# A change to a kernel

A Trainium2 kernel in raw Bass. Each change is traced through the code before it is run; then its result is given, and at the end why.

## The inputs

From the reference program:

~~~python
kernel_name = 'mk_audio_tower_d2_tok_audfeat768_r4_2b9d48'
~~~

The reference program's inputs, by name, type and shape:

~~~text
x: float32 [64, 256, 192]
L0_tok_w: float32 [192, 192]
L0_attn_time_decay: float32 [192]
L0_attn_time_first: float32 [192]
L0_attn_time_mix_k: float32 [1, 1, 192]
L0_attn_time_mix_v: float32 [1, 1, 192]
L0_attn_time_mix_r: float32 [1, 1, 192]
L0_attn_Wk: float32 [192, 192]
L0_attn_Wv: float32 [192, 192]
L0_attn_Wr: float32 [192, 192]
L0_attn_Wo: float32 [192, 192]
L0_ffn_in_weight: float32 [768, 192]
L0_ffn_in_bias: float32 [768]
L0_ffn_out_weight: float32 [768, 192]
L1_attn_Wq: float32 [192, 192]
L1_attn_Wk: float32 [192, 192]
L1_attn_bk: float32 [192]
L1_attn_Wv: float32 [192, 192]
L1_attn_bv: float32 [192]
L1_attn_gq: float32 [192]
L1_attn_gk: float32 [192]
L1_attn_Wo: float32 [192, 192]
L1_attn_bo: float32 [192]
L1_ffn_router_w: float32 [8, 192]
L1_ffn_w1: float32 [8, 192, 768]
L1_ffn_b1: float32 [8, 768]
L1_ffn_w2: float32 [8, 768, 192]
L1_ffn_b2: float32 [8, 192]
~~~

## The kernel

This version passes the check below. Parts that the changes do not touch are left out, as marked.

~~~python
from contextlib import ExitStack
import concourse.bass as bass
from concourse import mybir
ALU = mybir.AluOpType
ACT = mybir.ActivationFunctionType
AX = mybir.AxisListType
F32 = mybir.dt.float32
F32R = mybir.dt.float32r
BF16 = mybir.dt.bfloat16
U32 = mybir.dt.uint32
I32 = mybir.dt.int32
P = 128
# ... lines 13 to 20 left out
    def link(self, ins, alone=None):
        self.n += 1
        ins.then_inc(self.sem, 1)
        self.engine.wait_ge(self.sem, self.base + self.n)
        if alone:
            alone(self.engine)
    def end(self):
        assert self.n == self.per_round, (self.n, self.per_round)
def build_tower(nc, a, out):
    NB, T2, C = a["x"].shape
    T = T2 // 2
    F = a["L0_ffn_upT"].shape[1]
    E = a["L1_ffn_routerT"].shape[1]
    HEADS, HD = 12, C // 12
    KC, CL = 2, C - P
    G = 4
    NG = NB // G
    N = G * T
    SEG, M = G + G // 2, N + N // 2
    SIDES = ((slice(0, G), slice(0, N)), (slice(G, SEG), slice(N, M)))
    FM = F // P
    HJ, HC = 4, HEADS // 4
    ET = 512
    ES = ET // P
    REGION = NB * T + ET
    NF, EH = NB * T * 2 // ET, ET // 2
    NT = NF + E - 1
    MAXT = NB * T // ET
    EARLY = 4
    NFU, NU = NF - EARLY, NT - EARLY
# ... lines 51 to 53 left out
    ROW = INFO + C + CL
    assert T == P and N == 512 and 2 * CL == P and NT > 2 * LB and EARLY == LB
    seen = N * (NG - 1)
    assert 2 * seen >= E * 3 * ET and seen >= (E - 1) * ET
    rows_in = nc.dram_tensor("expert_rows_in", (E * REGION + ET, ROW), F32).ap()
    total = out.rearrange("b p c -> (b p) c")
    b1_columns = nc.dram_tensor("b1_columns", (E * P, FM), F32).ap()
    with ExitStack() as ctx:
        def sb(name, shape, dt=F32):
            return ctx.enter_context(nc.sbuf_tensor(name, shape, dt))
        ps = ctx.enter_context(nc.psum_tensor("ps", [P, 8, 512], F32))
# ... lines 65 to 68 left out
        pad_row = sb("pad_row", [1, E], I32)
# ... lines 70 to 77 left out
        w_k = sg("w_k", [P, KC, C])
        w_k_diag = sg("w_k_diag", [P, P])
        w_v = sg("w_v", [P, KC, C])
        w_v_diag = sg("w_v_diag", [P, P])
        w_r = sg("w_r", [P, KC, C])
        w_r_diag = sg("w_r_diag", [P, P])
# ... lines 84 to 93 left out
        tanh_r = sg("tanh_r", [P, M])
# ... lines 95 to 104 left out
        xr, keep = flat(1), steps(1)
        xk, take = flat(2), flat(2)
        xv, take_v = flat(3), flat(3)
        dT = flat(4)
        tanh_d = buf[5][:, 0:G * C].rearrange("p (t c) -> p t c", c=C)
        k_s = sg("k_s", [P, M])
        v_c = sg("v_c", [P, M])
        hB = sg("hB", [P, G, C])
        hnB = sg("hnB", [P, G, C])
        hTB = sg("hTB", [P, KC, N], F32R)
        hTB_lo = sg("hTB_lo", [P, KC, N], F32R)
        hC = sg("hC", [P, G, C])
        hnC = sg("hnC", [P, G, C])
# ... lines 118 to 127 left out
        hTC = sg("hTC", [P, KC, N])
        before = sg("before", [P, P], BF16)
# ... lines 130 to 133 left out
        region_off = sg("region_off", [P, G, E])
# ... lines 135 to 149 left out
        rstdB = sg("rstdB", [P, G])
        shiftB = sg("shiftB", [P, G])
# ... lines 152 to 154 left out
        rstdC = sg("rstdC", [P, G])
        shiftC = sg("shiftC", [P, G])
# ... lines 157 to 191 left out
        n_seen = sg("n_seen", [P, E])
        begun = sg("begun", [P, 2, NU])
        n_tok = sg("n_tok", [P, E])
        pad_token = sg("pad_token", [P, ES], I32)
        pad_tile = xt[:, :, 0:ROW]
# ... lines 197 to 201 left out
        at = [0, E * MAXT, 2 * E * MAXT, 3 * E * MAXT, 3 * E * MAXT + NU * 2 * E, 3 * E * MAXT + NU * 3 * E]
# ... lines 203 to 248 left out
        names = """tok_in weights_in passed gaps_zeroed ident_ready pool_consts dve_consts
            x_loaded x_diffed dT_psum dT_ready tok_psum tanh_ready
            a_stats a_rstd a_hn a_hT_psum a_hT xr_ready xk_ready xv_ready r_psum k_psum v_psum
            tanh_r_ready k_ready v_ready
            keep_arg keep_ready take_arg take_ready z_ready zexp_ready sy_ready
            oproj_psum h_kept hB_ready
            b_stats b_rstd b_hn b_hT_psum b_hT b_low up_high up_split up_psum hid_ready down_psum hC_ready
            c_stats c_rstd c_hn c_hT_psum c_hT
            res_ready qkv_psum qkv_out qk_stats qk_rstd q_norm k_norm kT_psum kT_ready qT_psum qT_ready
# ... lines 258 to 264 stand in the diff
            d_wkv d_tok d_b d_c d_r d_qk d_v d_route d_init d_table d_exp d_pick d_w2
            p_a p_b p_c p_r p_qk p_count p_tok p_init""".split()
        S = {n: ctx.enter_context(nc.semaphore(n)) for n in names}
# ... lines 268 to 272 left out
        W1_LOADS, BIAS_LOADS = 3, 2
        e_rows_in = [ctx.enter_context(nc.semaphore(f"e_rows_in{b}")) for b in range(LB)]
# ... lines 275 to 280 stand in the diff
            if isinstance(i, int):
                return [i - n if 0 <= i - n < NG else None for n in range(-1, 5)]
            return [i - n for n in range(-1, 5)]
        def rounds(engine, round_):
            for i in range(-1, 5):
                round_(i)
            with engine.Fori(5, NG - 1) as i:
# ... lines 288 to 334 left out
        def compact(bank):
            return ps[:, bank:bank + 2, :].rearrange("p b n -> p (b n)")[:, 2 * N - M:2 * N]
# ... lines 337 to 339 left out
        def _(sp):
            x_view = a["x"].rearrange("b (t two) c -> t b (two c)", two=2)
            sp.dma_start(xt[:, :, :], x_view[:, 0:G, :]).then_inc(S["x_loaded"], 16)
            for dst, src in chunked(w_tok, a["L0_tok_w"]):
                sp.dma_start(dst, src).then_inc(S["tok_in"], 16)
# ... lines 345 to 350 left out
            for dst, src in loads:
                sp.dma_start(dst, src).then_inc(S["weights_in"], 16)
            half = C // 2
# ... lines 354 to 359 left out
            for dst, src in loads[-4:]:
                sp.dma_start(dst, src, allow_slow_non_contiguous=True).then_inc(S["weights_in"], 16)
# ... lines 362 to 371 left out
            for dst, src in later:
                sp.dma_start(dst, src).then_inc(S["weights_in"], 16)
# ... lines 374 to 378 left out
            for dst, src in gaps:
                sp.dma_start(dst, src, allow_slow_non_contiguous=True).then_inc(S["weights_in"], 16)
            sp.dma_start(b1_rows, a["L1_ffn_b1"].rearrange("e (m p) -> (e m) p", p=P)).then_inc(S["b1_in"], 16)
            assert len(loads) + len(later) + len(gaps) == SP_LOADS, (len(loads), len(later), len(gaps))
            def load_x(g):
                sp.wait_ge(S["a_stats"], g)
                sp.dma_start(xt[:, :, :], x_view[:, bass.ds(g * G, G), :]).then_inc(S["x_loaded"], 16)
            total_view = total.rearrange("(b p) c -> p b c", p=T)
            def store_h(g):
                sp.wait_ge(S["hF_ready"], G * (g + 1))
                sp.dma_start(total_view[:, bass.ds(g * G, G), :], resC[:, :, :]).then_inc(S["h_stored"], 16)
# ... lines 390 to 404 left out
            keep_h(NG - 1)
            store_h(NG - 4)
            store_h(NG - 3)
            store_h(NG - 2)
# ... lines 409 to 420 stand in the diff
                    sp.wait_ge(S["e_picked"], j - LB + 1)
                    sp.wait_ge(S["e_xT_psum"], j - LB + 1)
                at = sp.value_load(tile_row[0:1, bass.ds(j, 1)], min_val=0, max_val=E * REGION)
                sp.dma_start(ex[u][:, 0:subtiles(t), :],
                             rows_in[bass.ds(at, rows_of(t)), :].rearrange("(p s) c -> p s c", s=subtiles(t)))\
# ... lines 426 to 428 left out
            def biases_of(t, e):
# ... lines 430 to 432 left out
                sp.dma_start(eb1[u][:, :], b1_columns[bass.ds(e * P, P), :]).then_inc(e_bias[u], 16)
# ... lines 434 to 437 left out
            def load_weights(t):
# ... lines 439 to 443 left out
                sp.dma_start(w1_raw[b][:, 0, :], w1[bass.ds(e * C, CH), :]).then_inc(e_w1[b], 16)
                for half in range(2):
                    sp.dma_start(w1_raw[b][half * CL:(half + 1) * CL, 1, :],
                                 w1[bass.ds(e * C + CH, CL), :]).then_inc(e_w1[b], 16)
# ... lines 448 to 457 left out
            sp.wait_ge(S["first_ready"], 1)
            sp.wait_ge(S["b1_stored"], 16)
            load_weights(early(0))
            sp.wait_ge(S["scattered"], 16 * 2 * G * (NG - 1))
# ... lines 462 to 465 left out
            load_rows(early(3))
# ... lines 467 to 473 stand in the diff
            sp.wait_ge(S["e_added"], added((0, NT - 1), 0))
        @block.tensor
        def _(pe):
# ... lines 477 to 484 left out
            def tokens_out(bank, xT, w):
# ... lines 486 to 488 left out
                def x(n, t, k):
                    at = k * N + (2 * n + t) * T
# ... lines 491 to 504 left out
            def channels_out(bank, w, w_diag, rhs):
                out, half = compact(bank), N // 2
# ... lines 507 to 516 left out
            def tokens_paired(bank, xT, w):
# ... lines 518 to 520 left out
                for n, t in tiles:
                    at = (2 * n + t) * T
                    nc.tensor.matmul(o(n, t), xT[:, at:at + T], w[:, 0, :], start=(t == 0), stop=False)
                for n, t in tiles:
                    at = N + t * T
                    last = nc.tensor.matmul(o(n, t), xT[side(n), at:at + T], w[side(n), 1, :],
                                            start=False, stop=(t == 1))
                return last
            def a_delta(g):
# ... lines 530 to 536 stand in the diff
                pe.wait_ge(S["dT_ready"], g + 1)
                if isinstance(g, int) and g == 0:
                    pe.wait_ge(S["tok_in"], 16 * KC)
                tokens_out(0, dT, w_tok).then_inc(S["tok_psum"], 1)
            def expert_biases():
                pe.wait_ge(S["b1_in"], 16)
                nc.tensor.transpose(ps[0:P, 7, 0:E * FM], b1_rows,
                                    ident[0:E * FM, 0:E * FM]).then_inc(S["b1_psum"], 1)
            def a_hidden(g):
                if isinstance(g, int) and g == 0:
                    expert_biases()
                pe.wait_ge(S["a_hn"], g + 1)
                if not isinstance(g, int) or g > 0:
# ... lines 550 to 570 stand in the diff
                    pe.wait_ge(S["tanh_ready"], ga + 1)
                tokens_paired(0, sy, w_o).then_inc(S["oproj_psum"], 1)
            def b_transposes(g):
                pe.wait_ge(S["b_hn"], g + 1)
                if not isinstance(g, int) or g > 1:
                    pe.wait_ge(S["hF_ready"], G * (g - 1))
                transposes(hnB, 2).then_inc(S["b_hT_psum"], 1)
            def c_transposes(g):
                pe.wait_ge(S["c_hn"], g + 1)
                if not isinstance(g, int) or g > 0:
                    pe.wait_ge(S["exp_ready"], 2 * G * g - 1)
                transposes(hnC, 4).then_inc(S["c_hT_psum"], 1)
# ... lines 583 to 587 left out
            def b_mlp_up(g, m):
                if isinstance(g, int) and g == 0 and m == 0:
                    pe.wait_ge(S["up_split"], 1)
                pe.wait_ge(S["b_low"], g + 1)
                if m >= 2:
                    pe.wait_ge(S["hid_ready"], FM * g + m - 1)
# ... lines 594 to 604 left out
            def b_mlp_down(g, ts):
                pe.wait_ge(S["hid_ready"], FM * g + FM)
                for t in ts:
                    for m in range(FM):
                        last = nc.tensor.matmul(ps[:, 2 + t // 2, (t % 2) * C:(t % 2 + 1) * C],
                                                hid[:, m, t * T:(t + 1) * T], w_down[:, m, :],
                                                start=(m == 0), stop=(m == FM - 1))
                if t == G - 1:
                    last.then_inc(S["down_psum"], 1)
            def c_qkv(g, ts):
                pe.wait_ge(S["c_hT"], g + 1)
                half = C + C // 2
# ... lines 617 to 622 stand in the diff
                        pe.wait_ge(S["qkv_out"], G * g + t - 1)
                    for n in range(2):
                        nc.tensor.matmul(o(t, n), hTC[:, n, t * T:(t + 1) * T], w_qkv[:, n, n, :],
                                         start=True, stop=False)
                    nc.tensor.matmul(o(t, 0)[:, C:half], ones_bf[:, :], b_qkv[:, 0:C // 2], start=False, stop=False)
# ... lines 628 to 639 left out
            def counts(groups):
                pe.wait_ge(S["base_ready"], groups)
                nc.tensor.matmul(ps[:, 7, 0:E], ones_bf[:, :], run_bf[:, :],
                                 start=True, stop=True).then_inc(S["counts_psum"], 1)
            def c_keys(g, gr):
                if gr is not None:
                    pe.wait_ge(S["slots_ready"], gr + 1)
# ... lines 647 to 653 stand in the diff
                if t == 0:
                    pe.wait_ge(S["q_norm"], g + 1)
                    pe.wait_ge(S["kT_ready"], G * g + G)
                else:
                    pe.wait_ge(S["qT_ready"], G * g + t)
                    if gb is not None:
                        pe.wait_ge(S["hC_ready"], gb + 1)
                heads_transposed(7 if t == 0 else 3, qpad, t).then_inc(S["qT_psum"], 1)
            def c_scores(g, t, half):
# ... lines 663 to 666 left out
                else:
                    pe.wait_ge(S["exp_ready"], 2 * (G * g + t - 1) + half + 1)
# ... lines 669 to 674 left out
            def c_values(g, t, gb):
                pe.wait_ge(S["vpad_ready"], G * g + t + 1)
                if t == 0 and gb is not None:
                    pe.wait_ge(S["hC_ready"], gb + 1)
# ... lines 679 to 720 left out
            def e_transposes(t):
                j, u = number(t), t[1]
                pe.wait_ge(e_rows_in[u], (t[0] + 1) * 16)
                if at_least(t, 1):
                    pe.wait_ge(S["x_low"], j)
                    pe.wait_ge(S["e_hid"], FM * (j - 1) + 4)
# ... lines 727 to 731 left out
            def e_up(t):
# ... lines 733 to 736 left out
                if at_least(t, 1):
                    pe.wait_ge(S["e_hid"], FM * j)
                for m in range(FM):
                    if m >= 4:
                        pe.wait_ge(S["e_hid"], FM * j + m - 3)
                    if m == 3 and not at_least(t, 1):
                        pe.wait_ge(S["hF_ready"], G * NG)
# ... lines 744 to 750 left out
            def e_down(t):
                j, b = number(t), t[1] % HB
                pe.wait_ge(S["e_hid"], FM * j + FM)
                pe.wait_ge(S["e_hid_low"], FM * j + FM)
# ... lines 755 to 757 left out
                else:
                    pe.wait_ge(S["counted"], 1)
                for s in range(subtiles(t)):
                    q = slice(s * P, (s + 1) * P)
                    for m in range(FM):
                        nc.tensor.matmul(ps[:, 4 + s, 0:2 * C], h_hi[b][:, m, q], w2_hl[b][:, m, :],
                                         start=(m == 0), stop=False)
# ... lines 765 to 772 stand in the diff
                if gr is not None: c_scores(gr, 3, 0)
                if gr is not None: c_project(gr, 0)
                if gr is not None: c_scores(gr, 3, 1)
                if gr is not None: c_project(gr, 1)
                if last_round(i): e_transposes(early(0))
                if gr is not None: c_values(gr, 2, gc)
                if ga is not None: a_v(ga)
# ... lines 780 to 806 left out
                if gc is not None: c_scores(gc, 0, 1)
                if gb is not None: b_mlp_down(gb, (3,))
                if ga is not None: a_project(ga, gn)
                if gc is not None: c_queries(gc, 1, gb)
                if gc is not None: c_scores(gc, 1, 0)
                if gn is not None: a_hidden(gn)
                if gc is not None: c_scores(gc, 1, 1)
# ... lines 814 to 820 stand in the diff
            pe.wait_ge(S["slots_ready"], NG)
            counts(NG)
# ... lines 823 to 832 left out
        def _(act):
            def two(bank, rows, cols):
                return ps[0:rows, bank:bank + 2, 0:cols]
            def normalise(dst, src, scale, bias, ts):
                for n, t in enumerate(ts):
                    last = nc.scalar.activation(dst(n), src(n), ACT.Identity, bias=bias[:, t:t + 1],
                                                scale=scale[:, t:t + 1])
                return last
            def ln_out(g, name, dst, src, scale, bias):
                act.wait_ge(S[f"{name}_rstd"], g + 1)
                normalise(lambda t: dst[:, t, :], lambda t: src[:, t, :], scale, bias,
                          range(G)).then_inc(S[f"{name}_hn"], 1)
            def a_out(g):
                act.wait_ge(S["a_rstd"], g + 1)
                normalise(lambda t: hnA[:, t * T:(t + 1) * T], lambda t: hA[:, t, 0:P], rstdA, shiftA, range(G))
                normalise(lambda t: hnA[:, N + t % 2 * T + t // 2 * CL:N + t % 2 * T + (t // 2 + 1) * CL],
                          lambda t: hA[:, t, P:C], rstdA, shiftA, range(G)).then_inc(S["a_hn"], 1)
# ... lines 850 to 862 left out
            def c_k_norm(g):
                act.wait_ge(S["qk_rstd"], g + 1)
                normalise(lambda t: kpad[:, t, :, 0:HD], lambda t: heads(qk[:, t, 1, :]), rstd_qk, shift_qk,
                          range(1, 2 * G, 2)).then_inc(S["k_norm"], 1)
# ... lines 867 to 870 left out
            def a_delta(g):
                act.wait_ge(S["dT_psum"], g + 1)
                nc.scalar.activation(dT.rearrange("p (k n) -> p k n", k=KC), two(0, P, N),
                                     ACT.Copy).then_inc(S["dT_ready"], 1)
            def a_scores(g):
                act.wait_ge(S["tok_psum"], g + 1)
                nc.scalar.activation(tanh_d.rearrange("p (h t) c -> p h (t c)", h=2), two(0, P, 2 * C),
                                     ACT.Tanh, scale=0.5).then_inc(S["tanh_ready"], 1)
            def expert_biases():
                act.wait_ge(S["b1_psum"], 1)
                nc.scalar.activation(b1_cols, ps[0:P, 7, 0:E * FM], ACT.Copy).then_inc(S["b1_ready"], 1)
                act.wait_ge(S["b1_ready"], 1)
                act.dma_start(b1_columns.rearrange("(e p) m -> p e m", p=P),
                              b1_cols.rearrange("p (e m) -> p e m", m=FM)).then_inc(S["b1_stored"], 16)
            def a_hidden(g):
                act.wait_ge(S["a_hT_psum"], g + 1)
# ... lines 887 to 901 stand in the diff
            def a_take_exp(g):
                act.wait_ge(S["take_arg"], g + 1)
                nc.scalar.activation(take, take, ACT.Exp).then_inc(S["take_ready"], 1)
            def a_z_exp(g):
                act.wait_ge(S["z_ready"], g + 1)
                nc.scalar.activation(z_s, z_s, ACT.Exp).then_inc(S["zexp_ready"], 1)
            def transposed(g, name, dst, bank):
                act.wait_ge(S[f"{name}_hT_psum"], g + 1)
                nc.scalar.activation(dst[:, :, :], two(bank, P, N), ACT.Copy).then_inc(S[f"{name}_hT"], 1)
            def b_gelu(g, m):
                if isinstance(g, int) and g == 0 and m == 0:
                    act.wait_ge(S["b1_stored"], 16)
                act.wait_ge(S["up_psum"], FM * g + m + 1)
                nc.scalar.activation(hid[:, m, :], ps[:, 2 + m % 2, :], ACT.Gelu,
                                     bias=b_up[:, m:m + 1]).then_inc(S["hid_ready"], 1)
            def c_qkv(g, t):
                act.wait_ge(S["qkv_psum"], G * g + t + 1)
                if not isinstance(g, int) or g > 0:
                    act.wait_ge(S["vpad_ready"], G * (g - 1) + t + 1)
                bank = 4 + 2 * (t % 2)
                nc.scalar.activation(qk[:, t, :, :], two(bank, P, C), ACT.Copy)
                nc.scalar.activation(v_s[:, t, :].rearrange("p (two c) -> p two c", two=2),
                                     ps[:, bank:bank + 2, C:C + C // 2], ACT.Copy).then_inc(S["qkv_out"], 1)
            def c_queries(g, t):
                act.wait_ge(S["qT_psum"], G * g + t + 1)
                nc.scalar.activation(qT[:, t % 2, :], queries_bank(t), ACT.Copy).then_inc(S["qT_ready"], 1)
            def c_exps(g, t, half):
                act.wait_ge(S["max_ready"], 2 * (G * g + t) + half + 1)
# ... lines 930 to 935 left out
            def c_values(g, t):
                act.wait_ge(S["oT_psum"], G * g + t + 1)
                nc.scalar.activation(oT[:, t % 2, 0, :], ps[:, 2, 0:P], ACT.Copy)
                nc.scalar.activation(oT[0:C - P, t % 2, 1, :], ps[0:C - P, 2, P:2 * P],
                                     ACT.Copy).then_inc(S["oT_ready"], 1)
            def r_twice(g):
                act.wait_ge(S["r_hn"], g + 1)
                nc.scalar.activation(hnR_twice, hnR[:, :, CH:C], ACT.Copy).then_inc(S["r_twice"], 1)
            def r_gap(g):
# ... lines 945 to 947 left out
                nc.scalar.activation(rowR[:, :, 0], gap[:, :], ACT.Tanh, scale=-0.5).then_inc(S["egap_ready"], 1)
            def e_weights(t):
                b = t[1] % HB
                act.wait_ge(e_w1[b], uses(t) * 16 * W1_LOADS)
                if at_least(t, HB):
                    act.wait_ge(S["e_up_psum"], FM * (number(t) - HB + 1))
                nc.scalar.activation(w1_hi[b][:, :, :], w1_raw[b][:, :, :], ACT.Copy).then_inc(S["w_high"], 1)
            def e_rows(t):
                b = t[1] % HB
                act.wait_ge(S["e_xT_psum"], number(t) + 1)
                if at_least(t, HB):
                    act.wait_ge(S["e_up_psum"], FM * (number(t) - HB + 1))
                nc.scalar.activation(x_hl[b][:, :, 0:rows_of(t)], ps[:, rows_bank(t):rows_bank(t) + 2, 0:rows_of(t)],
                                     ACT.Copy).then_inc(S["x_high"], 1)
            def e_gelu(t, ms=range(FM)):
                j, u, b, n = number(t), t[1], t[1] % HB, rows_of(t)
                for m in ms:
                    act.wait_ge(S["e_up_psum"], FM * j + m + 1)
# ... lines 966 to 969 left out
                    if at_least(t, 1):
                        act.wait_ge(S["e_hid_low"], FM * (j - 1) + m + 1)
# ... lines 972 to 981 stand in the diff
                if gr is not None: c_residual(gr)
                if gr is not None: c_queries(gr, 0)
                if ga is not None: a_out(ga)
                if gr is not None: c_exps(gr, 0, 0)
                if gr is not None: c_queries(gr, 1)
                if gr is not None: c_exps(gr, 0, 1)
                if ga is not None: a_hidden(ga)
# ... lines 989 to 1039 left out
            for dst, src in loads:
                act.dma_start(dst, src).then_inc(S["weights_in"], 16)
# ... lines 1042 to 1060 left out
        def _(pool):
# ... lines 1062 to 1109 left out
            def r_tokens(g):
# ... lines 1111 to 1114 left out
                if not isinstance(g, int) or g > 0:
# ... lines 1116 to 1118 left out
                tokens.link(nc.gpsimd.tensor_scalar(token_f[:, :], token_f[:, :], float(N), None, ALU.add))
                tokens.end()
# ... lines 1121 to 1128 stand in the diff
                        n = s * G + t
                        nc.gpsimd.indirect_dma_start(
                            rows_in, bass.IndirectOffsetOnAxis(ap=slot_i[:, n:n + 1], axis=0),
                            rowR[:, t, :], None).then_inc(S["scattered"], 16)
            def e_weights(t):
                b = t[1] % HB
                pool.wait_ge(S["w_high"], splits(t))
                if at_least(t, HB):
                    pool.wait_ge(S["e_up_psum"], FM * (number(t) - HB + 1))
# ... lines 1138 to 1150 left out
            def round_(i):
                _, ga, _, gc, gr, gs = stages(i)
# ... lines 1153 to 1168 left out
            pool.wait_ge(S["h_stored"], 16 * NG)
            expert_steps(pool, e_step, 1)
        @block.vector
        def _(dve):
# ... lines 1173 to 1189 left out
            def constants():
# ... lines 1191 to 1217 left out
            tok = Chain(dve, S["d_tok"], 4)
            wkv = Chain(dve, S["d_wkv"], 9)
            lns = {name: Chain(dve, S[f"d_{name}"], 1) for name in "bcr"}
# ... lines 1221 to 1227 stand in the diff
                chain.link(last, stand_alone)
                for t in range(n):
                    last = nc.vector.bn_aggr(mv[:, t, :], st[:, t, :])
                return last
            def a_delta(g):
                dve.wait_ge(S["x_loaded"], 16 * (g + 1))
                nc.vector.tensor_tensor(delta, xt[:, :, 0:C], xt[:, :, C:2 * C],
                                        ALU.subtract).then_inc(S["x_diffed"], 1)
                if isinstance(g, int) and g == 0:
                    zeros()
            def a_tokens(g):
                dve.wait_ge(S["tanh_ready"], g + 1)
                if not isinstance(g, int) or g > 0:
                    dve.wait_ge(S["h_kept"], 16 * g)
                tok.begin(g)
                tok.link(nc.vector.scalar_tensor_tensor(tanh_d, tanh_d, 1.0, delta, ALU.add, ALU.mult))
                tok.link(nc.vector.scalar_tensor_tensor(hA[:, :, :], tanh_d, 0.5, xt[:, :, C:2 * C],
# ... lines 1245 to 1257 stand in the diff
                            chan[:, mix, k:k + 1], hTA[:, segs, 0:T], ALU.mult, ALU.add)
                    last.then_inc(S[name], 1)
            keep_flat = flat(1)
            def a_exponents(g):
                dve.wait_ge(S["k_ready"], g + 1)
# ... lines 1263 to 1268 stand in the diff
                        o_s[:, cols].rearrange("p (g t) -> p g t", t=T)[:, :, 1:T],
                        chan[:, 0, k:k + 1],
# ... lines 1271 to 1273 left out
                nc.vector.tensor_tensor(take, k_s[:, :], o_s[:, 1:M + 1], ALU.subtract).then_inc(S["take_arg"], 1)
            def a_fraction_args(g):
# ... lines 1276 to 1283 left out
            def a_scan_p(g):
                wkv.begin(g, 2)
                dve.wait_ge(S["take_ready"], g + 1)
                dve.wait_ge(S["v_ready"], g + 1)
                wkv.link(nc.vector.tensor_tensor(take_v, take, v_c[:, :], ALU.mult))
                dve.wait_ge(S["keep_ready"], g + 1)
                nc.vector.tensor_tensor_scan(p_s[:, 1:M + 1], keep_flat, take_v, 0.0, ALU.mult, ALU.add)
            def a_scan_q(g):
                wkv.begin(g, 3)
                wkv.link(nc.vector.tensor_tensor_scan(q_s[:, 1:M + 1], keep_flat, take, 0.0, ALU.mult, ALU.add))
            def a_denominator(g):
                wkv.begin(g, 4)
                dve.wait_ge(S["zexp_ready"], g + 1)
                wkv.link(nc.vector.tensor_tensor(keep_flat, z_s, q_s[:, 0:M], ALU.add))
            def a_numerator(g):
                wkv.begin(g, 6)
                wkv.link(nc.vector.tensor_tensor(take_v, z_s, v_c[:, :], ALU.mult))
                wkv.link(nc.vector.tensor_tensor(take_v, take_v, p_s[:, 0:M], ALU.add))
            def a_reciprocal(g, n):
                q = M // 4
                last = nc.vector.reciprocal(keep_flat[:, n * q:(n + 1) * q], keep_flat[:, n * q:(n + 1) * q])
                if n == 3:
                    wkv.begin(g, 5)
                    wkv.link(last)
            def a_gate(g):
                dve.wait_ge(S["tanh_r_ready"], g + 1)
                wkv.begin(g, 8)
                wkv.link(nc.vector.scalar_tensor_tensor(take, tanh_r[:, :], 1.0, take_v, ALU.add, ALU.mult))
                wkv.end()
                nc.vector.tensor_tensor(sy[:, :], take, keep_flat, ALU.mult).then_inc(S["sy_ready"], 1)
            def a_residual(g):
                dve.wait_ge(S["oproj_psum"], g + 1)
                dve.wait_ge(S["h_kept"], 16 * (g + 1))
                nc.vector.scalar_tensor_tensor(
                    hB[:, :, :].rearrange("p (h t) c -> p h (t c)", h=2), ps[:, 0:2, 0:2 * C], 0.5,
                    hA_kept[:, :, :].rearrange("p (h t) c -> p h (t c)", h=2), ALU.mult,
                    ALU.add).then_inc(S["hB_ready"], 1)
# ... lines 1321 to 1325 left out
            def b_mlp_add(g, gc):
# ... lines 1327 to 1334 left out
            def b_stats(g):
                dve.wait_ge(S["hB_ready"], g + 1)
                ln_stats(g, "b", hB, statsB, mvB)
            def c_qk_stats(g):
                dve.wait_ge(S["qkv_out"], G * g + G)
                qkc.begin(g)
                statistics(qkc, lambda n: qk[:, n // 2, n % 2, :], stats_qk, mv_qk, 2 * G).then_inc(S["qk_stats"], 1)
                qkc.end()
            def up_halves():
                dve.wait_ge(S["weights_in"], 16 * N_LOADS)
                nc.vector.tensor_copy(up_hi[:, :, :], up_raw).then_inc(S["up_high"], 1)
                dve.wait_ge(S["up_high"], 1)
                nc.vector.tensor_tensor(up_lo[:, :, :], up_raw, up_hi[:, :, :].bitcast(F32),
                                        ALU.subtract).then_inc(S["up_split"], 1)
            def b_low(g):
                dve.wait_ge(S["b_hT"], g + 1)
                nc.vector.tensor_tensor(hTB_lo[:, :, :], ps[:, 2:4, :], hTB[:, :, :].bitcast(F32),
                                        ALU.subtract).then_inc(S["b_low"], 1)
            def c_keys(g, t):
                dve.wait_ge(S["kT_psum"], G * g + t + 1)
                nc.vector.tensor_tensor(kT[:, t, :].rearrange("p (c k) -> p c k", k=P),
                                        ps[:, 4 + t, 0:HC * P].rearrange("p (c k) -> p c k", k=P),
                                        gamma[:, :].rearrange("p (c o) -> p c o", o=1).to_broadcast([P, HC, P]),
                                        ALU.mult).then_inc(S["kT_ready"], 1)
            def c_max(g, t, half):
                dve.wait_ge(S["scores_psum"], 2 * (G * g + t) + half + 1)
# ... lines 1361 to 1364 left out
            def c_values(g, t):
# ... lines 1366 to 1394 left out
            def pad_fill():
                table.begin(0)
                link = table.link
# ... lines 1398 to 1408 stand in the diff
                link(nc.vector.max_index(most_i[:, :], most_n[:, :], n_seen[:, :]))
# ... lines 1410 to 1412 left out
                nc.vector.tensor_scalar(most_off[:, 0:3], tile_i[0:1, 0:3], float(ET), None, ALU.mult)
# ... lines 1414 to 1423 left out
                nc.vector.scalar_tensor_tensor(tile_row[:, 0:EARLY], expert_of[0:1, 0:EARLY], float(REGION), most_off[:, :],
                                               ALU.mult, ALU.add).then_inc(S["first_ready"], 1)
# ... lines 1426 to 1454 left out
            def r_place(g):
# ... lines 1456 to 1467 left out
                nc.vector.tensor_scalar(rowR[:, :, 1], rowR[:, :, 0], -0.5, 0.5, ALU.mult, ALU.add)
# ... lines 1469 to 1475 stand in the diff
            w2_chain = Chain(dve, S["d_w2"], 1)
# ... lines 1477 to 1486 left out
            def e_low(t, ms=range(FM)):
                j, b, n = number(t), t[1] % HB, rows_of(t)
                for m in ms:
                    dve.wait_ge(S["e_hid"], FM * j + m + 1)
# ... lines 1491 to 1513 left out
            def e_result(t):
# ... lines 1515 to 1526 left out
                exp_chain.end()
# ... lines 1528 to 1535 stand in the diff
                if isinstance(gs, int) and gs == NG - 1:
# ... lines 1537 to 1539 left out
                if isinstance(gs, int) and gs == NG - 1:
# ... lines 1541 to 1552 left out
                if gb is not None: a_gate(gb)
                if gr is not None: c_max(gr, 0, 0)
                if gn is not None: a_delta(gn)
                if gr is not None: c_max(gr, 0, 1)
                if gc is not None: b_mlp_add(gc, gr)
                if gb is not None: a_residual(gb)
                if gr is not None: c_max(gr, 1, 0)
# ... lines 1560 to 1566 stand in the diff
                if gr is not None: c_values(gr, 1)
                if last_round(i): e_weights(early(0))
                if gr is not None: c_max(gr, 3, 0)
                if gr is not None: c_attn_add(gr, 0)
                if gr is not None: c_values(gr, 2)
# ... lines 1572 to 1580 left out
                if ga is not None: a_scan_q(ga)
                if gc is not None: c_qk_stats(gc)
                if gb is not None: b_low(gb)
                if ga is not None: a_denominator(ga)
            rounds(dve, round_)
# ... lines 1586 to 1594 stand in the diff
            link(nc.vector.tensor_scalar(n_less[:, :], n_tok[:, :], float(-EH), None, ALU.add))
            nc.vector.tensor_tensor(over[:, :, :], per(n_tok[:, :], 0, [P, E, MAXT]), mth[:, :, :], ALU.is_gt)
# ... lines 1597 to 1646 left out
            dve.sem_inc(S["table_ready"], 1)
# ... lines 1648 to 1700 left out
~~~

## The check

Each version is built for the chip and then run in the instruction-level simulator with its race detector on. The run must end, and the outputs must be finite and agree with the reference within bounds. A version can fail by a data race, a semaphore race, a deadlock, NaN or inf, wrong values, a read of memory that it has not written, or a refusal by the build. The simulator fills memory that was never written with NaN and refuses most reads of bytes that still belong to an earlier tile.

## Change 1, to the kernel above

~~~diff
--- before.py
+++ after.py
@@ -258,7 +258,7 @@
             scores_psum max_ready exp_ready vpad_ready oT_psum oT_ready aproj_psum hF_ready h_stored
             r_stats r_rstd r_hn r_hT_psum r_hT r_twice
             logits_psum picked_ready base_ready tokens_ready place_psum gap_ready egap_ready slots_ready scattered
-            counts_psum pad_tile_ready pads_ready pads_stored first_ready counted table_ready
+            counts_psum pad_tile_ready pads_ready pads_stored seen first_ready counted table_ready
             b1_in b1_psum b1_ready b1_stored
             w_high w_low w2_split e_xT_psum x_high x_low e_up_psum e_hid e_hid_low e_down_psum
             e_picked e_y e_added
@@ -275,6 +275,16 @@
         block = ctx.enter_context(nc.Block())
         def stand_alone(engine):
             engine.sem_inc(S["passed"], 1)
+        def filling(g):
+            return isinstance(g, int) and g < 3
+        def fill_round(i):
+            return isinstance(i, int) and 0 <= i < 3
+        def after_fill(i):
+            return isinstance(i, int) and i == 3
+        def wkv_banks(g):
+            if not filling(g):
+                return dict(r=0, k=0, v=0)
+            return dict(r=4, k=0, v=6) if g < 2 else dict(r=6, k=0, v=0)
         def queries_bank(t):
             return ps[:, 7 if t == 0 else 3, 0:HC * P]
         def stages(i):
@@ -409,12 +419,6 @@
             sp.wait_ge(S["pad_tile_ready"], 1)
             sp.dma_start(rows_in[E * REGION:E * REGION + ET, :].rearrange("(p s) c -> p s c", s=ES),
                          pad_tile).then_inc(S["pads_stored"], 16)
-            sp.wait_ge(S["pads_ready"], 1)
-            for e in range(E):
-                at = sp.value_load(pad_row[0:1, e:e + 1], min_val=e * REGION, max_val=(e + 1) * REGION - 2 * ET)
-                for half in range(2):
-                    sp.dma_start(rows_in[bass.ds(at + half * ET, ET), :].rearrange("(p s) c -> p s c", s=ES),
-                                 pad_tile).then_inc(S["pads_stored"], 16)
             def load_rows(t):
                 j, u = number(t), t[1]
                 if at_least(t, LB):
@@ -467,7 +471,12 @@
             load_biases(early(2))
             store_h(NG - 1)
             load_weights(early(3))
-            sp.wait_ge(S["pads_stored"], 16 * (2 * E + 1))
+            sp.wait_ge(S["pads_ready"], 1)
+            for e in range(E):
+                at = sp.value_load(pad_row[0:1, e:e + 1], min_val=e * REGION, max_val=(e + 1) * REGION - ET)
+                sp.dma_start(rows_in[bass.ds(at, ET), :].rearrange("(p s) c -> p s c", s=ES),
+                             pad_tile).then_inc(S["pads_stored"], 16)
+            sp.wait_ge(S["pads_stored"], 16 * (E + 1))
             sp.wait_ge(S["scattered"], 16 * 2 * G * NG)
             sp.wait_ge(S["table_ready"], 1)
             expert_steps(sp, e_step, EARLY)
@@ -530,7 +539,9 @@
                 pe.wait_ge(S["x_diffed"], g + 1)
                 if isinstance(g, int) and g == 0:
                     pe.wait_ge(S["ident_ready"], 1)
-                if not isinstance(g, int) or g > 0:
+                if isinstance(g, int) and 0 < g < 3:
+                    pe.wait_ge(S["k_ready"], g)
+                elif not isinstance(g, int) or g > 0:
                     pe.wait_ge(S["v_ready"], g)
                 transposes(xt, 0).then_inc(S["dT_psum"], 1)
             def a_scores(g):
@@ -550,21 +561,22 @@
                     pe.wait_ge(S["hB_ready"], g)
                 transposes_paired(hnA, 0).then_inc(S["a_hT_psum"], 1)
             def a_r(g):
+                pe.wait_ge(S["xr_ready"], g + 1)
+                channels_out(wkv_banks(g)["r"], w_r, w_r_diag, xr).then_inc(S["r_psum"], 1)
+            def a_k(g):
                 if isinstance(g, int) and g == 0:
                     pe.wait_ge(S["weights_in"], 16 * N_LOADS)
                     pe.wait_ge(S["pool_consts"], 1)
                     pe.wait_ge(S["dve_consts"], 1)
                     pe.wait_ge(S["b1_ready"], 1)
-                pe.wait_ge(S["xr_ready"], g + 1)
-                channels_out(0, w_r, w_r_diag, xr).then_inc(S["r_psum"], 1)
-            def a_k(g):
                 pe.wait_ge(S["xk_ready"], g + 1)
-                pe.wait_ge(S["tanh_r_ready"], g + 1)
-                channels_out(0, w_k, w_k_diag, xk).then_inc(S["k_psum"], 1)
+                if not filling(g):
+                    pe.wait_ge(S["tanh_r_ready"], g + 1)
+                channels_out(wkv_banks(g)["k"], w_k, w_k_diag, xk).then_inc(S["k_psum"], 1)
             def a_v(g):
                 pe.wait_ge(S["xv_ready"], g + 1)
                 pe.wait_ge(S["k_ready"], g + 1)
-                channels_out(0, w_v, w_v_diag, xv).then_inc(S["v_psum"], 1)
+                channels_out(wkv_banks(g)["v"], w_v, w_v_diag, xv).then_inc(S["v_psum"], 1)
             def a_project(g, ga):
                 pe.wait_ge(S["sy_ready"], g + 1)
                 if ga is not None:
@@ -617,6 +629,8 @@
                 def o(t, n):
                     return ps[:, 4 + 2 * (t % 2) + n, 0:half]
                 for t in ts:
+                    if t == 1 and isinstance(g, int) and g == 0:
+                        pe.wait_ge(S["tanh_r_ready"], 3)
                     if t == 1 and (not isinstance(g, int) or g > 0):
                         pe.wait_ge(S["exp_ready"], 2 * G * g)
                     if t >= 2:
@@ -647,7 +661,7 @@
                 pe.wait_ge(S["k_norm"], g + 1)
                 if isinstance(gr, int) and gr == NG - 2:
                     counts(gr + 1)
-                    pe.wait_ge(S["pads_ready"], 1)
+                    pe.wait_ge(S["seen"], 1)
                 for t in range(G):
                     heads_transposed(4 + t, kpad, t).then_inc(S["kT_psum"], 1)
             def c_queries(g, t, gb=None):
@@ -765,8 +779,44 @@
                         last = nc.tensor.matmul(ps[:, 4 + s, 0:C], h_lo[b][:, m, q], w2_hl[b][:, m, 0:C],
                                                 start=False, stop=(m == FM - 1))
                 last.then_inc(S["e_down_psum"], 1)
+            def fill(gn, ga, gb, gc):
+                if gc is not None: c_transposes(gc)
+                a_k(ga)
+                a_r(ga)
+                if ga < 2: a_delta(gn)
+                if gb is not None: b_transposes(gb)
+                a_v(ga)
+                if gc is not None: c_qkv(gc, (0, 1))
+                if ga == 2: a_delta(gn)
+                if gc is not None: c_qkv(gc, (2, 3))
+                if gb is not None:
+                    b_mlp_up(gb, 0)
+                    b_mlp_up(gb, 1)
+                a_scores(gn)
+                if gb is not None:
+                    for m in range(2, FM):
+                        b_mlp_up(gb, m)
+                if gc is not None: c_keys(gc, None)
+                if gb is not None: b_mlp_down(gb, (0, 1))
+                if gc is not None: c_queries(gc, 0)
+                if gb is not None: b_mlp_down(gb, (2,))
+                if gc is not None: c_scores(gc, 0, 0)
+                if gc is not None: c_scores(gc, 0, 1)
+                if gb is not None: b_mlp_down(gb, (3,))
+                a_project(ga, gn)
+                if gc is not None: c_queries(gc, 1, gb)
+                if gc is not None: c_scores(gc, 1, 0)
+                a_hidden(gn)
+                if gc is not None:
+                    c_scores(gc, 1, 1)
+                    c_queries(gc, 2, gb)
+                    c_values(gc, 0, gb)
+                    c_scores(gc, 2, 0)
+                    a_r(gn)
+                    c_scores(gc, 2, 1)
             def round_(i):
                 gn, ga, gb, gc, gr, _ = stages(i)
+                if fill_round(i): return fill(gn, ga, gb, gc)
                 if gr is not None: c_queries(gr, 3, gc)
                 if ga is not None: a_k(ga)
                 if gr is not None: c_values(gr, 1, gc)
@@ -814,7 +864,7 @@
                 if gc is not None: c_queries(gc, 2, gb)
                 if gc is not None: c_values(gc, 0, gb)
                 if gc is not None: c_scores(gc, 2, 0)
-                if gn is not None: a_r(gn)
+                if gn is not None and not filling(gn): a_r(gn)
                 if gc is not None: c_scores(gc, 2, 1)
             rounds(pe, round_)
             e_transposes(early(2))
@@ -887,15 +937,15 @@
                 nc.scalar.activation(hTA[:, :, 1:T + 1], compact(0).rearrange("p (s t) -> p s t", t=T),
                                      ACT.Copy).then_inc(S["a_hT"], 1)
             def a_gate(g):
-                if isinstance(g, int) and g == 0:
+                act.wait_ge(S["r_psum"], g + 1)
+                nc.scalar.activation(tanh_r[:, :], compact(wkv_banks(g)["r"]), ACT.Tanh, scale=0.5).then_inc(S["tanh_r_ready"], 1)
+            def a_kv(g, name, dst):
+                if isinstance(g, int) and g == 0 and name == "k":
                     expert_biases()
                     act.wait_ge(S["weights_in"], 16 * N_LOADS)
                     act.wait_ge(S["dve_consts"], 1)
-                act.wait_ge(S["r_psum"], g + 1)
-                nc.scalar.activation(tanh_r[:, :], compact(0), ACT.Tanh, scale=0.5).then_inc(S["tanh_r_ready"], 1)
-            def a_kv(g, name, dst):
                 act.wait_ge(S[f"{name}_psum"], g + 1)
-                nc.scalar.activation(dst[:, :], compact(0), ACT.Copy).then_inc(S[f"{name}_ready"], 1)
+                nc.scalar.activation(dst[:, :], compact(wkv_banks(g)[name]), ACT.Copy).then_inc(S[f"{name}_ready"], 1)
             def a_keep_exp(g):
                 act.wait_ge(S["keep_arg"], g + 1)
                 nc.scalar.activation(keep[:, :, 1:T], keep[:, :, 1:T], ACT.Exp).then_inc(S["keep_ready"], 1)
@@ -972,10 +1022,39 @@
                     nc.scalar.activation(h_full[:, m, 0:n], ps[:, m % 4, 0:n], ACT.Gelu, bias=eb1[u][:, m:m + 1])
                     nc.scalar.activation(h_hi[b][:, m, 0:n], ps[:, m % 4, 0:n], ACT.Gelu,
                                          bias=eb1[u][:, m:m + 1]).then_inc(S["e_hid"], 1)
+            def fill(gn, ga, gb, gc):
+                if ga == 0: a_scores(ga)
+                if gc is not None: b_gelu(gc, 4)
+                if gc is not None: b_gelu(gc, 5)
+                a_out(ga)
+                a_hidden(ga)
+                if gc is not None: ln_out(gc, "c", hnC, hC, rstdC, shiftC)
+                if gc is not None: transposed(gc, "c", hTC, 4)
+                if gb is not None: ln_out(gb, "b", hnB, hB, rstdB, shiftB)
+                a_kv(ga, "k", k_s)
+                a_gate(ga)
+                if ga < 2: a_delta(gn)
+                if gb is not None: transposed(gb, "b", hTB, 2)
+                a_kv(ga, "v", v_c)
+                a_take_exp(ga)
+                a_keep_exp(ga)
+                if gc is not None: c_qkv(gc, 0)
+                if gc is not None: c_qkv(gc, 1)
+                if ga == 2: a_delta(gn)
+                if gc is not None: c_qkv(gc, 2)
+                if gc is not None: c_qkv(gc, 3)
+                a_z_exp(ga)
+                if gb is not None: b_gelu(gb, 0)
+                if gb is not None: b_gelu(gb, 1)
+                a_scores(gn)
+                if gc is not None: c_k_norm(gc)
+                if gb is not None: b_gelu(gb, 2)
+                if gb is not None: b_gelu(gb, 3)
             def round_(i):
                 gn, ga, gb, gc, gr, gs = stages(i)
+                if fill_round(i): return fill(gn, ga, gb, gc)
                 if gs is not None: r_gap(gs)
-                if ga is not None: a_scores(ga)
+                if ga is not None and not after_fill(i): a_scores(ga)
                 if gc is not None: b_gelu(gc, 4)
                 if gc is not None: b_gelu(gc, 5)
                 if gr is not None: c_q_norm(gr)
@@ -1121,8 +1200,6 @@
             def r_scatter(g):
                 pool.wait_ge(S["slots_ready"], g + 1)
                 pool.wait_ge(S["r_twice"], g + 1)
-                if isinstance(g, int) and g == NG - 1:
-                    pool.wait_ge(S["pads_stored"], 16 * (2 * E + 1))
                 stand_alone(pool)
                 for s in range(2):
                     for t in range(G):
@@ -1221,7 +1298,7 @@
             qkc = Chain(dve, S["d_qk"], 1)
             vch = Chain(dve, S["d_v"], G)
             route = Chain(dve, S["d_route"], 7)
-            table = Chain(dve, S["d_table"], 37)
+            table = Chain(dve, S["d_table"], 36)
             def statistics(chain, src, st, mv, n):
                 for t in range(n):
                     last = nc.vector.bn_stats(st[:, t, :], src(t))
@@ -1245,13 +1322,12 @@
                                                         ALU.mult, ALU.add))
                 statistics(tok, lambda t: hA[:, t, :], statsA, mvA, G).then_inc(S["a_stats"], 1)
             def a_mix(g):
-                if isinstance(g, int) and g == 0:
-                    constants()
                 dve.wait_ge(S["a_hT"], g + 1)
                 tok.begin(g, 3)
                 tok.link(nc.vector.tensor_tensor(diff, hTA[:, :, 1:T + 1], hTA[:, :, 0:T], ALU.subtract))
                 tok.end()
-                for mix, dst, name in ((4, xr, "xr_ready"), (2, xk, "xk_ready"), (3, xv, "xv_ready")):
+                mixes = ((4, xr, "xr_ready"), (2, xk, "xk_ready"), (3, xv, "xv_ready"))
+                for mix, dst, name in (mixes[1], mixes[0], mixes[2]) if filling(g) else mixes:
                     for k, (segs, cols) in enumerate(SIDES):
                         last = nc.vector.scalar_tensor_tensor(
                             dst[:, cols].rearrange("p (g t) -> p g t", t=T), diff[:, segs, :],
@@ -1263,6 +1339,8 @@
                 wkv.begin(g)
                 wkv.link(nc.vector.tensor_tensor_scan(o_s[:, 1:M + 1], decay[:, :, :].rearrange("p g t -> p (g t)"),
                                                       k_s[:, :], 0.0, ALU.add, ALU.max))
+                if filling(g):
+                    dve.wait_ge(S["r_psum"], g + 1)
                 for k, (segs, cols) in enumerate(SIDES):
                     nc.vector.scalar_tensor_tensor(
                         keep[:, segs, 1:T],
@@ -1398,11 +1476,10 @@
                 dve.wait_ge(S["a_stats"], NG)
                 link(nc.vector.memset(pad_tile, 0.0))
                 nc.vector.tensor_copy(pad_tile[:, :, 4], pad_token[:, :]).then_inc(S["pad_tile_ready"], 1)
-            def pad_rows():
+            def count_seen():
                 dve.wait_ge(S["counts_psum"], 1)
-                table.link(nc.vector.tensor_copy(n_seen[:, :], ps[:, 7, 0:E]))
-                nc.vector.tensor_tensor(pad_row[:, :], n_seen[0:1, :], region_off[0:1, 0, :],
-                                        ALU.add).then_inc(S["pads_ready"], 1)
+                nc.vector.tensor_copy(n_seen[:, :], ps[:, 7, 0:E]).then_inc(S["seen"], 1)
+                dve.wait_ge(S["seen"], 1)
             def first_tiles():
                 link = table.link
                 link(nc.vector.max(most_n[:, :], n_seen[:, :]))
@@ -1469,7 +1546,7 @@
                 nc.vector.tensor_copy(slot_i[:, :], slot_f[:, :]).then_inc(S["slots_ready"], 1)
                 route.end()
                 if isinstance(g, int) and g == NG - 2:
-                    pad_rows()
+                    count_seen()
                     first_tiles()
             pick_chain = Chain(dve, S["d_pick"], 2)
             exp_chain = Chain(dve, S["d_exp"], RESULT_LINKS)
@@ -1528,8 +1605,30 @@
                 nc.vector.tensor_tensor(ey[b][:, 0:n, :], ey[b][:, 0:n, :],
                                         eweight[u][:, 0:n].rearrange("p (s o) -> p s o", o=1)
                                         .to_broadcast([P, n, C]), ALU.mult).then_inc(S["e_y"], 1)
+            def fill(gn, ga, gb, gc):
+                if gb is not None:
+                    for n in range(4):
+                        a_reciprocal(gb, n)
+                a_tokens(ga)
+                if gb is not None: a_numerator(gb)
+                if gb is not None: a_gate(gb)
+                if ga == 0: constants()
+                a_delta(gn)
+                if gc is not None: b_mlp_add(gc, None)
+                if gb is not None: a_residual(gb)
+                if gb is not None: b_stats(gb)
+                a_mix(ga)
+                if ga == 0: up_halves()
+                a_exponents(ga)
+                a_fraction_args(ga)
+                if gb is not None: b_low(gb)
+                a_scan_p(ga)
+                a_scan_q(ga)
+                if gc is not None: c_qk_stats(gc)
+                a_denominator(ga)
             def round_(i):
                 gn, ga, gb, gc, gr, gs = stages(i)
+                if fill_round(i): return fill(gn, ga, gb, gc)
                 if gb is not None: a_reciprocal(gb, 0)
                 if gb is not None: a_reciprocal(gb, 1)
                 if gb is not None: a_reciprocal(gb, 2)
@@ -1560,7 +1659,6 @@
                 if gr is not None: c_max(gr, 1, 1)
                 if gr is not None: c_values(gr, 0)
                 if ga is not None: a_mix(ga)
-                if isinstance(ga, int) and ga == 0: up_halves()
                 if gr is not None: c_max(gr, 2, 0)
                 if gb is not None: b_stats(gb)
                 if gr is not None: c_max(gr, 2, 1)
@@ -1586,9 +1684,12 @@
             link = table.link
             dve.wait_ge(S["counts_psum"], 2)
             nc.vector.tensor_copy(n_tok[:, :], ps[:, 7, 0:E]).then_inc(S["counted"], 1)
+            dve.wait_ge(S["counted"], 1)
+            nc.vector.tensor_tensor(pad_row[:, :], n_tok[0:1, :], region_off[0:1, 0, :],
+                                    ALU.add).then_inc(S["pads_ready"], 1)
             e_rows(early(2))
             e_low(early(1), (0, 1, 2))
-            dve.wait_ge(S["counted"], 1)
+            dve.wait_ge(S["pads_ready"], 1)
             link(nc.vector.scalar_tensor_tensor(n_tok[:, :], taken[:, 0, :], float(-ET), n_tok[:, :], ALU.mult, ALU.add))
             def per(ap, n, shape):
                 return ap.rearrange("p (o e) -> p o e" if n else "p (e o) -> p e o", o=1).to_broadcast(shape)
~~~

### Trace

Step 1. The hunks in order:
- A new semaphore `seen`.
- New helpers `filling`, `fill_round`, `after_fill` and `wkv_banks`. The banks are r=4, k=0, v=6 for groups 0 and 1; r=6, k=0, v=0 for group 2; all 0 later.
- SP: the pad stores move from before the early loads to after `load_weights(early(3))`. They are ET rows per expert instead of 2*ET, and `pads_stored` counts E+1.
- PE: `a_delta(g)` waits on `k_ready` for g = 1, 2. The first-group waits move from `a_r` to `a_k`. `a_k` drops `tanh_r_ready` while filling. `c_qkv` gains a wait on `tanh_r_ready` 3, and `c_keys` waits on `seen`.
- PE `fill` replaces rounds 0 to 2; the normal round skips `a_r(gn)` while filling.
- ACT: banks parametrised, `expert_biases` moved into `a_kv`, and a `fill` with `a_scores(gn)` one round early.
- Pool: the last scatter loses its `pads_stored` wait.
- DVE: `table` has 36 links, `constants` moves, the mix order changes, `a_exponents` waits on `r_psum`, `count_seen` is new, `fill` is new, and `pad_row` is computed from `n_tok`.

Step 2. Is every group's work issued exactly once? At i=-1 only gn=0 exists, and PE skips `a_r(0)`. Round 0 issues `a_k(0)`, `a_r(0)`, `a_v(0)`; round 1 does group 1; round 2 does group 2. `a_r(gn)` inside `if gc is not None` runs only at i=2, giving `a_r(3)` in bank 0. Round 3 then runs `a_k(3)`, which waits `tanh_r_ready` 4. On ACT, `a_scores(0)` runs at `if ga == 0`, groups 1 to 3 run in the fill tails, and round 3 skips by `after_fill`. `b_gelu` 0 to 3 of group 0 run in round 1, and 4 and 5 in round 2. The counts match.

Step 3. Banks 0/1. k(0) is read by ACT, giving `k_ready` 1. `a_delta(1)` waits exactly that, and v(0) is in 6/7. For group 2, v is back in 0/1, and `a_delta(3)` takes the other branch, `v_ready` 3. Both streams place `a_delta(3)` after `a_v(2)`. `a_project(0, 1)` waits `tanh_ready` 2, which follows ACT's read of the scores. Each write is behind its reader.

Step 4. Banks 4 to 7. `expert_biases` uses bank 7, and `a_k(0)` waits `b1_ready` before `a_v(0)` writes 6/7. r(1) over r(0) in 4/5: `xr_ready` 2 comes from DVE after `a_gate(0)`, which waited `tanh_r_ready` 1. r(2) over v(1) in 6/7: `xr_ready` 3 follows DVE's `a_scan_p(1)`, which waited `v_ready` 2. `c_transposes(0)` writes 4/5 after `c_hn` 1, and ACT issues that after gate(1) has read. ACT is strict FIFO, and DVE has also observed `tanh_r_ready` 2 by the `a_mix(2)` chain. `c_qkv` t=1 uses banks 6/7, where r(2) may be unread; `pe.wait_ge(S["tanh_r_ready"], 3)` closes it.

Step 5. Does `keep`, sharing buffer 1 with `xr`, overwrite the operand of `a_r`? With k before r, `k_ready` no longer implies r is done. The line `if filling(g): dve.wait_ge(S["r_psum"], g + 1)` stands before the write of `keep`. `take` over `xk` follows `k_ready`, and `take_v` over `xv` follows `v_ready`. From group 3 on, `a_k` waits `tanh_r_ready` again, so `k_ready` covers r.

Step 6. Other reuse. `tanh_r(1)` needs `r_psum` 2, behind `xr_ready` 2, behind DVE `a_gate(0)`. `hTA(1)` needs `a_hT_psum` 2, behind `hB_ready` 1, which DVE raises in round 1 after `a_mix(0)`. `tanh_d(1)` is written after ACT waited `z_ready` 1, and `a_tokens(0)` is earlier still on DVE. `dT(1)` is now written before `v_ready`, possibly while the xv mix still reads `diff`. The address of `diff` is in a left-out line; buffer 4 is printed only as `dT`. No printed overlap exists.

Step 7. Deadlock in round 0? ACT `a_kv(0,"k")` emits `b1_ready` before waiting `k_psum`, so PE's wait in `a_k(0)` is met. `dve_consts` comes from `constants()`, which follows only `a_tokens(0)`. `a_delta(1)` on DVE needs `x_loaded` 32, released by `a_stats` 1 from `a_tokens(0)`. PE then waits `sy_ready` 1 in `a_project(0,1)`. DVE raises it in round 1 after `a_tokens(1)`, which needs `tanh_ready` 2 and so `a_scores(1)`, issued earlier. No cycle.

Step 8. Round 2. DVE does `b_mlp_add(0)`, `a_residual(1)`, `b_stats(1)`, `a_mix(2)`. ACT does a(2), c(0), b(1), k(2). PE does c, k, r, b, v. The statistics order a, c, b, qk equals the old DVE order, so Pool's unseen order keeps its partners. `b_transposes(1)` into banks 2/3 waits `b_hn` 2, behind `b_stats(1)`, behind `b_mlp_add(0)`. PE's `c_queries(0,0)` waits on `q_norm` and `kT_ready`. ACT supplies `q_norm` with gr=0 in round 3; the DVE call of `c_keys` is left out, but it cannot belong to gc before `c_qk_stats(gc)`.

Step 9. Chains. `tok` still has three links, then `a_mix` at 3. `wkv` goes 5, 6, 7, 8 in fill, with `a_reciprocal` before `a_numerator`, so the sequence stays monotone. `table` loses only the link of `pad_rows`: 37-1 = 36. The new copy uses `seen` and DVE waits `seen` before `first_tiles` reads `n_seen`. PE overwrites bank 7 in `c_keys` only after `seen`.

Step 10. Pads. Do ET rows suffice, and do they collide with the last scatter? The start is `n_tok + region_off`, the first row above all scattered rows of the expert, so pads and scatters are disjoint without the Pool wait. A tile reaches at most n+ET-1. With n ≤ NB*T, the end is ≤ NB*T+ET = REGION; `max_val` (e+1)*REGION-ET matches. Early tiles lie inside rows already seen, below the pads. SP waits `16 * (E + 1)`: one common store plus E. The full count means all data landed, as the Trainium skill's DMA page on the increment of 16 states.

Step 11. `pad_row` is written after `counted`, and SP reads it after `pads_ready`. The next DVE write of `n_tok` stands behind `dve.wait_ge(S["pads_ready"], 1)`. DVE raises `pads_ready` before any wait on late SP work, and the early loads are issued earlier, so the SP wait ends.

Step 12. `pad_tile` is `xt`, now read by DMA later. Might an expert buffer share it, previously ordered by Pool's removed wait? The allocations are left out. No printed expert buffer names `xt`, and the early loads already ran without waiting for the pads.

Step 13. Weighing. No printed line leaves an access open. The riskiest new access is `keep` over `xr` with k before r, closed by the `r_psum` wait; next is `c_qkv` in banks 6/7, closed by `tanh_r_ready` 3. What remains is hidden aliasing of `xt` or `diff`. The forecast is a pass.

Verdict before the run: it passes the check (chance of passing: 80 in 100).

### Result

The version passed the check. It also gave the right result on a Trainium2 chip.

## Why change 1 passed

A near version failed with a data race:

~~~text
RaceCondition: Single-core race (core 0)
WRITE(n_tok) without proper synchronization with prior op READ(n_tok) which is DVE instruction #2091, but this WRITE is only synchronized with DVE instructions through #2090.
Prior Instruction I-10662 : DVE TensorTensor wait:S[counted]>=1 out=[dt.int32@pad_row_set:[[8, 1], [1, 8]]] in=[dt.float32@n_tok_set:[[8, 1], [1, 8]], dt.float32@region_off_set:[[32, 1], [1, 8]]] op=AluOpType.add  update:S[pads_ready]++1
[cut]
~~~

From that version to this one:

~~~diff
--- before.py
+++ after.py
@@ -1690,5 +1690,5 @@
             e_rows(early(2))
             e_low(early(1), (0, 1, 2))
-            dve.wait_ge(S["counted"], 1)
+            dve.wait_ge(S["pads_ready"], 1)
             link(nc.vector.scalar_tensor_tensor(n_tok[:, :], taken[:, 0, :], float(-ET), n_tok[:, :], ALU.mult, ALU.add))
             def per(ap, n, shape):
~~~

Moving the `pad_row` computation gives `n_tok` a new reader on DVE. The order is now: copy of the counts into `n_tok` (`counted`), `tensor_tensor(pad_row, n_tok[0:1, :], region_off...)` (`pads_ready`), `e_rows`, `e_low`, then the `scalar_tensor_tensor` that overwrites `n_tok`. The line `dve.wait_ge(S["pads_ready"], 1)` before that overwrite covers the new read.

The near version waited there for `counted` again. That increment belongs to the copy, before the add, and says nothing about the add. Its message names exactly this: the add, with `wait:S[counted]>=1` and `update:S[pads_ready]++1`, is DVE #2091, while the write of `n_tok` is synchronised only through #2090. The only differing line is that wait.

In the kernel before the change, `pad_row` was built from `n_seen`, so `counted` was enough before the overwrite.

The deciding rule comes from the message: program order on DVE does not order a write behind an earlier read. The Trainium skill's VectorE page measures stale same-engine read-after-write without a semaphore, but not this write-after-read. Whether the near version would go wrong on a chip is not run here.

The trace in hindsight. Step 11 decided it: it placed the next write of `n_tok` behind the wait for `pads_ready`, the line the near version lacked. Step 13 ranked `keep` over `xr` and banks 6/7 as riskier; both closures stand in the code.

Steps 6 and 12 left the addresses of `diff` and of the expert buffers open, and step 8 placed DVE's `c_keys` and the content of `b_mlp_add` without their lines. Step 10's claim about the early tiles rests partly on left-out lines of `first_tiles`. The simulator pass settles those doubts for the checker on the inputs run; the chip result shows only right values there.

To carry over. When a change adds a reader of a buffer that the same DVE stream later overwrites, check that the overwrite stands behind a wait that covers the new reader, such as one on the reader's own increment; a wait on the increment of the instruction that filled the buffer does not cover it.
